# A change to a kernel

A Trainium2 kernel in raw Bass. Each change is traced through the code before it is run; then its result is given, and at the end why.

## The inputs

From the reference program:

~~~python
kernel_name = 'mk_xattn_seq_d2_seqx_r2_2a613f'
~~~

The reference program's inputs, by name, type and shape:

~~~text
x: float32 [2, 2048, 512]
ctx_1024: float32 [2, 77, 512]
mask_BxSxS2_ik0: int32 [2, 2048, 77]
L0_xattn_Wq: float32 [512, 512]
L0_xattn_bq: float32 [512]
L0_xattn_Wk: float32 [512, 512]
L0_xattn_bk: float32 [512]
L0_xattn_Wv: float32 [512, 512]
L0_xattn_bv: float32 [512]
L1_xattn_W_qkv: float32 [1536, 512]
L1_xattn_b_qkv: float32 [1536]
L1_xattn_W_o: float32 [512, 512]
L1_xattn_b_o: float32 [512]
L1_xattn_ln_gamma: float32 [512]
L1_xattn_ln_beta: float32 [512]
~~~

## The kernel

This version passes the check below. Parts that the changes do not touch are left out, as marked.

~~~python
from contextlib import ExitStack
import concourse.bass as bass
from concourse import mybir
F32 = mybir.dt.float32
F32R = mybir.dt.float32r
I32 = mybir.dt.int32
ALU = mybir.AluOpType
ACT = mybir.ActivationFunctionType
AX_X = mybir.AxisListType.X
BATCH, SEQ, DIM, KEYS = 2, 2048, 512, 77
HEADS = 16
HEAD_DIM = DIM // HEADS
P = 128
CH = DIM // P
GROUP_HEADS = P // HEAD_DIM
TILES = 4
BLOCK = TILES * P
BLOCKS = BATCH * SEQ // BLOCK
UNITS = BLOCKS * CH
GCOLS = GROUP_HEADS * KEYS
REST = HEAD_DIM
TAIL = KEYS - REST
AROWS = KEYS + TAIL
BROWS = KEYS + REST
QUERY = OUTPUT = 3 * CH + 2
NEG = -1000000000.0
LN_EPS = 1e-05
SCALE = 1.0 / float(HEAD_DIM) ** 0.5
TURN = 2 * CH
OUT_AT = {0: (0, 6), 1: (6, 14, 24), 2: (24, 28, 42), 3: (42, 44, 50, 52, 56)}
OUT_LAST = {0: (0, 4, 11), 1: (11, 14, 26), 2: (26, 28, 42)}
WARM = 8
Q = 32
PARTS = 3
PADDED = PARTS * Q
LEFT = KEYS - (PARTS - 1) * Q
PAIRS = GROUP_HEADS // 2
HALVES = 2
CT = 2 * P
PV = 512 - P
SPREADS = 7
LAST = BLOCKS - 1
def xattn_kernel(nc, xT, x, mask, ctxT, w0k, w0q, w0v, w1q, w1k, w1v, w1o, cols, rows, out):
    with ExitStack() as ctx:
        def sb(name, shape, dt=F32, stack=ctx):
            return stack.enter_context(nc.sbuf_tensor(name, shape, dt))
        def sem(name):
            return ctx.enter_context(nc.semaphore(name))
        with ExitStack() as prep:
            raw1 = sb("raw1", [P, CH, DIM], F32, prep)
            raw3 = sb("raw3", [P, CH, DIM], F32, prep)
            ctxT_sb = sb("ctxT_sb", [P, CH, BATCH * KEYS], F32, prep)
            v1T = sb("v1T", [P, CH, BATCH * KEYS], F32, prep)
            rest = sb("rest", [KEYS, BATCH, DIM], F32R, prep)
            v0T = sb("v0T", [P, CH, BATCH * KEYS], F32, prep)
            v0o = sb("v0o", [KEYS, BATCH, DIM], F32, prep)
            k0T = sb("k0T", [P, CH, BATCH * KEYS], F32, prep)
            raw0 = sb("raw0", [P, CH, DIM], F32, prep)
            bq0_wide = sb("bq0_wide", [P, CH, P], F32, prep)
            bo_sb = sb("bo_sb", [P, DIM], F32, prep)
            before_y = 4 * CH * BLOCK + (1 + 2) * GROUP_HEADS * PADDED * TILES
            taken = 3 * CH * DIM + 2 * BATCH * DIM + 4 * CH * BATCH * KEYS + CH * P + DIM
            sb("unused", [P, before_y - taken], F32, prep)
            raw2 = sb("raw2", [P, CH, DIM], F32, prep)
# ... lines 65 to 75 left out
        u_a = sb("u_a", [AROWS, BATCH, DIM], F32R)
        u_b = sb("u_b", [BROWS, BATCH, DIM], F32R)
# ... lines 78 to 108 left out
        ps_qo = ctx.enter_context(nc.psum_tensor("ps_qo", [P, 2, 512], F32))
        ps_hi = ctx.enter_context(nc.psum_tensor("ps_hi", [P, 2, 512], F32))
        ps_mid = ctx.enter_context(nc.psum_tensor("ps_mid", [P, 4, 512], F32))
        ps_q, ps_out = ps_qo[:, 0], ps_qo[:, 1]
        ps_s = [ps_mid[:, 0], ps_mid[:, 1], ps_hi[:, 0], ps_hi[:, 1]]
        ps_ab = ps_mid[:, 2:4]
        bank = [ps_q] + ps_s + [ps_mid[:, 2], ps_mid[:, 3], ps_out]
        last_out = bank[1:5]
        ld_ctx, ld_cols, ld_rows = sem("ld_ctx"), sem("ld_cols"), sem("ld_rows")
        ld_w0k, ld_w0q = [sem(f"ld_w0k{c}") for c in range(CH)], [sem(f"ld_w0q{c}") for c in range(CH)]
        ld_w0v, ld_w1q = sem("ld_w0v"), sem("ld_w1q")
        ld_w1k, ld_w1v, ld_w1o = sem("ld_w1k"), sem("ld_w1v"), sem("ld_w1o")
        ld_xT, ld_mask, ld_bo = sem("ld_xT"), sem("ld_mask"), sem("ld_bo")
        ld_x = [sem(f"ld_x{t}") for t in range(TILES)]
        ld_last = [sem(f"ld_last{t}") for t in range(TILES)]
        u_copied, v0_copied = sem("u_copied"), sem("v0_copied")
        u_stacked, v0_stacked, p0_stacked = [sem("u_stacked0"), sem("u_stacked1")], sem("v0_stacked"), sem("p0_stacked")
        v1_spread, pad_zero, half_done = sem("v1_spread"), sem("pad_zero"), sem("half_done")
        stored = [sem(f"stored{t}") for t in range(TILES)]
        mm_k0T, mm_a0, mm_c0, mm_v0T = sem("mm_k0T"), sem("mm_a0"), sem("mm_c0"), sem("mm_v0T")
        mm_v0, mm_u, mm_k1T, mm_v1T, mm_v1 = sem("mm_v0"), sem("mm_u"), sem("mm_k1T"), sem("mm_v1T"), sem("mm_v1")
        k0T_ready, v0T_ready, k1T_ready, v1T_ready = sem("k0T_ready"), sem("v0T_ready"), sem("k1T_ready"), sem("v1T_ready")
        wq_h_ready, wo_h_ready, u_h_ready = sem("wq_h_ready"), sem("wo_h_ready"), sem("u_h_ready")
        bk1_ready = sem("bk1_ready")
        a0_ready, c0_ready, bq0_ready, u_ready, v0o_ready = sem("a0_ready"), sem("c0_ready"), sem("bq0_ready"), sem("u_ready"), sem("v0o_ready")
        v0_h_ready, v0_ready = sem("v0_h_ready"), sem("v0_ready")
        v1_ready, wo_ready = sem("v1_ready"), sem("wo_ready")
# ... lines 136 to 148 left out
        add0_done, sel0_done, max0_done, sub0_done = sem("add0_done"), sem("sel0_done"), sem("max0_done"), sem("sub0_done")
# ... lines 150 to 152 left out
        def units(i, k):
            return TURN * i + k
        def pairs(i, k, a):
            return PAIRS * units(i, k) + a
        def heads(i, k, h):
            return GROUP_HEADS * TURN * i + GROUP_HEADS * k + h
        def blocks(i, b):
            return 2 * i + b
        def wait(eng, semaphore, count):
            if not (type(count) is int and count <= 0):
                eng.wait_ge(semaphore, count)
        def unit_exists(i, k):
            return type(i) is not int or 0 <= k < UNITS
        def is_last(i, b):
            return type(i) is int and b == LAST
        def block_exists(i, b):
            return type(i) is not int or 0 <= b < BLOCKS
        def slot(r, n):
            return (n - r) % PARTS if r < PARTS else n
        def in_two(ap):
            return ap.rearrange("p (u i r) -> p i u r", i=2, r=Q)
        def two_banks(banks):
            return banks[:, :, 0:CT].rearrange("p i (u r) -> p i u r", r=Q)
        def in_four(ap):
            return ap.rearrange("p (t i r) -> p i t r", t=TILES, r=Q)
        def four_banks(banks):
            return banks[:, :, PV:512].rearrange("p i (t r) -> p i t r", r=Q)
        def halved(k):
            return k < CH - 1 or k >= UNITS - 2
        def halved_ahead(k):
            return k if k < CH - 1 else CH - 1 + k - (UNITS - 2)
        def rows_of_context(k, ap):
            return in_two(ap) if halved(k) else in_four(ap)
        def banks_of_context(k):
            if k == UNITS - 1:
                return two_banks(ps_qo)
            return two_banks(ps_ab) if halved(k) else four_banks(ps_mid)
        def banks_of_p0(b):
            return ps_ab[0:KEYS, :, CT:2 * CT] if b == 1 else ps_ab[0:KEYS, :, 0:CT]
        def part3(a_h, a_l, b_h, b_l):
            return ((a_h, b_h), (a_l, b_h), (a_h, b_l))
        def f32(ap):
            return ap.bitcast(F32)
        def wide(ap, n):
            return ap.unsqueeze(2).to_broadcast([ap.shape[0], ap.shape[1], n])
        block = ctx.enter_context(nc.Block())
        @block.sync
        def _(sp):
# ... lines 201 to 207 left out
            sp.dma_start(raw3[:], w0v.rearrange("(c p) e -> p c e", p=P)).then_inc(ld_w0v, 16)
            sp.dma_start(raw2[:], w1q.rearrange("(c p) e -> p c e", p=P)).then_inc(ld_w1q, 16)
            sp.wait_ge(mm_k0T, CH)
            sp.dma_start(raw0[:], w1k.rearrange("(c p) e -> p c e", p=P)).then_inc(ld_w1k, 16)
# ... lines 212 to 214 left out
            sp.dma_start(raw1[:], w1v.rearrange("(c p) e -> p c e", p=P)).then_inc(ld_w1v, 16)
            def next_x(i, b, first, last):
                if not block_exists(i, b + 1):
                    return
                j = i + (b + 1) // 2
                wait(sp, xl_ready, CH * blocks(i, b) + last)
                wait(sp, l0_done, blocks(i, b + 1))
                sp.dma_start(x_raw[:, first:last].rearrange("p c t -> p (c t)"),
                             xT[(b + 1) % 2, j, :, first * BLOCK:last * BLOCK]).then_inc(ld_xT, 16)
            def next_mask(i, b):
                if not block_exists(i, b + 1):
                    return
                j = i + (b + 1) // 2
                wait(sp, sel0_done, blocks(i, b + 1))
                sp.dma_start(mask_sb[:].rearrange("p t k -> p (t k)"), mask[(b + 1) % 2, j]).then_inc(ld_mask, 16)
            def load_rows(i, b, t):
                if not block_exists(i, b) or is_last(i, b):
                    return
                wait(sp, stored[t], 16 * blocks(i, b - 1))
                sp.dma_start(y[:, b % 2, t, :], x[b % 2, TILES * (i + b // 2) + t]).then_inc(ld_x[t], 16)
            def load_last(k, t):
                sp.wait_ge(s_done, k + 1)
                sp.dma_start(last_y[:, t], x[LAST % 2, TILES * (LAST // 2) + t]).then_inc(ld_last[t], 16)
            def store(i, b, t):
                if not block_exists(i, b):
                    return
                wait(sp, beta_done, TILES * b + t + 1)
                sp.dma_start(out[b % 2, i + b // 2, t], y[:, b % 2, t, :]).then_inc(stored[t], 16)
            def move(to, frm, done):
                sp.dma_start(f32(to), f32(frm)).then_inc(done, 16)
            def stack_weights(a, b, own, done, remaining, count):
                sp.wait_ge(remaining, count)
                move(a[KEYS:AROWS, own], rest[0:TAIL, own], done)
                move(b[KEYS:BROWS, own], rest[TAIL:KEYS, own], done)
            def stack_probs(i, b):
                if not block_exists(i, b):
                    return
                wait(sp, p0h_ready, blocks(i, b) + 1)
                move(p0_a[KEYS:AROWS, b % 2], p0_a[0:TAIL, b % 2], p0_stacked)
                move(p0_b[KEYS:BROWS, b % 2], p0_a[TAIL:KEYS, b % 2], p0_stacked)
            stack_weights(u_a, u_b, slice(0, 1), u_stacked[0], u_ready, 1)
            sp.wait_ge(p0_stacked, 32)
            next_x(0, 0, 0, 2)
            next_x(0, 0, 2, CH)
            next_mask(0, 0)
            sp.dma_start(raw3[:], w1o.rearrange("(c p) e -> p c e", p=P)).then_inc(ld_w1o, 16)
            sp.dma_start(rows_sb[:].rearrange("p a d -> p (a d)"),
                         flat[:, 0:2 * DIM].to_broadcast([P, 2 * DIM])).then_inc(ld_rows, 16)
            stack_weights(v0_a, v0_b, slice(0, BATCH), v0_stacked, v0_ready, BATCH)
            def spread(to, n, frm, count):
                sp.dma_start(v1[to:to + count, :, n], v1[frm:frm + count, :, 0]).then_inc(v1_spread, 16)
# ... lines 266 to 272 left out
            spread(3 * Q, 2, 2 * Q, LEFT)
            def step(i, k):
                g, b = k % CH, k // CH
                if k == 2:
                    next_x(i, b + 1, 0, 2)
                    stack_probs(i, b + 1)
                    stack_weights(u_a, u_b, slice(1, 2), u_stacked[1], u_ready, 2)
                if k == CH:
                    sp.wait_ge(mm_u, BATCH)
                    sp.wait_ge(wq_ready, 2)
                    sp.wait_ge(wq_l_ready, 2)
                if g == 0:
                    wait(sp, s_done, units(i, k))
# ... lines 286 to 314 left out
            def store_last(t):
                sp.wait_ge(last_beta_done, t + 1)
                sp.dma_start(out[LAST % 2, LAST // 2, t], last_y[:, t, :]).then_inc(stored[t], 16)
# ... lines 318 to 328 left out
        def _(pool):
            def x_rest(i, b, c):
                if not block_exists(i, b):
                    return
                wait(pool, xh_ready, CH * blocks(i, b) + c + 1)
                nc.gpsimd.tensor_tensor(x_l[:, b % 2, c], x_raw[:, c], f32(x_h[:, b % 2, c]), ALU.subtract).then_inc(xl_ready, 1)
            nc.gpsimd.memset(ident[:], 0.0).then_inc(ident_zero, 1)
            pool.wait_ge(ident_zero, 1)
# ... lines 337 to 344 left out
            def wo_rest(c):
                pool.wait_ge(wo_h_ready, c + 1)
                nc.gpsimd.tensor_tensor(wo_l[:, c], raw3[:, c], f32(wo_h[:, c]), ALU.subtract).then_inc(wo_ready, 1)
            def scale_probs(i, k, h):
                if not unit_exists(i, k):
                    return
                wait(pool, rcp_done, heads(i, k, h) + 1)
                ap = prob[:, k % 2, :, h, 0:KEYS]
                nc.gpsimd.tensor_tensor(ap, ap, wide(rc[:, k % 2, h], KEYS), ALU.mult).then_inc(prob_done, 1)
            def root(i, b, h):
                if not block_exists(i, b):
                    return
                own = slice(2 * h, 2 * h + 2)
                wait(pool, var_done, 2 * blocks(i, b) + h + 1)
                nc.gpsimd.tensor_tensor(rs[:, own], ve[:, own], minus_half[:, own], ALU.pow).then_inc(rs_done, 1)
            def gamma(i, b, t):
                if not block_exists(i, b):
                    return
                wait(pool, z_done, TILES * blocks(i, b) + t + 1)
                nc.gpsimd.tensor_tensor(y[:, b % 2, t], y[:, b % 2, t], rows_sb[:, 0], ALU.mult).then_inc(gamma_done, 1)
            def beta(i, b, t):
                if not block_exists(i, b):
                    return
                wait(pool, gamma_done, TILES * blocks(i, b) + t + 1)
                nc.gpsimd.tensor_tensor(y[:, b % 2, t], y[:, b % 2, t], rows_sb[:, 1], ALU.add).then_inc(beta_done, 1)
            def affine(i, b, t):
                gamma(i, b, t)
                beta(i, b, t)
            def last_root(n):
                pool.wait_ge(last_ve_done, n + 1)
                nc.gpsimd.tensor_tensor(last_rs[:, n:n + 1], last_ve[:, n:n + 1], minus_half[:, 0:1], ALU.pow).then_inc(last_rs_done, 1)
# ... lines 376 to 405 left out
            def last_step():
                root(0, LAST - 1, 1)
                affine(0, LAST - 1, 1)
                affine(0, LAST - 1, 2)
                last_root(0)
                pool.wait_ge(last_beta_done, 1)
                gamma(0, LAST - 1, 3)
                last_root(1)
                pool.wait_ge(last_beta_done, 2)
                beta(0, LAST - 1, 3)
                last_root(2)
                last_root(3)
# ... lines 418 to 425 left out
        def _(act):
            act.dma_start(cols_sb[:].rearrange("p a c -> p (a c)"), cols).then_inc(ld_cols, 16)
            for c in range(1, CH, 2):
                act.dma_start(raw0[:, c], w0k.rearrange("(c p) e -> c p e", p=P)[c]).then_inc(ld_w0k[c], 16)
            def leave(banks, made, to, bias, ready, scale=1.0, first=0, last=CH):
                for c in range(first, last):
                    act.wait_ge(made, c // 2 + 1)
                    src = banks[c // 2][:, 0:2 * BATCH * KEYS].rearrange("p (e k) -> p e k", e=2)[:, c % 2]
                    nc.scalar.activation(to[:, c], src, ACT.Identity, bias=bias[:, c:c + 1], scale=scale).then_inc(ready, 1)
            def round_first_x():
                act.wait_ge(ld_xT, 16)
                for c in range(CH):
                    nc.scalar.activation(x_h[:, 0, c], x_raw[:, c], ACT.Copy).then_inc(xh_ready, 1)
            def exp0(i, b):
                if not block_exists(i, b):
                    return
                wait(act, sub0_done, blocks(i, b) + 1)
                nc.scalar.activation(m0[:], m0[:], ACT.Exp).then_inc(exp0_done, 1)
            def round_p0(i, b):
                if not block_exists(i, b):
                    return
                wait(act, p0t_done, blocks(i, b) + 1)
                nc.scalar.activation(p0_a[0:KEYS, b % 2].rearrange("p (i n) -> p i n", i=2), banks_of_p0(b), ACT.Copy).then_inc(p0h_ready, 1)
            def round_q(i, k):
                if not unit_exists(i, k):
                    return
                wait(act, q_done, units(i, k) + 1)
                nc.scalar.activation(q[:, k % 2], ps_q, ACT.Identity,
                                     bias=cols_sb[:, 3, k % CH:k % CH + 1]).then_inc(q_ready, 1)
            act.wait_ge(ld_cols, 16)
            nc.scalar.activation(bk1_scaled[:], cols_sb[:, 4], ACT.Copy, scale=SCALE).then_inc(bk1_ready, 1)
            for c in range(CH):
                act.wait_ge(mm_k0T, c + 1)
                nc.scalar.activation(k0T[:, c], bank[1 + c][:, 0:BATCH * KEYS], ACT.Identity,
                                     bias=cols_sb[:, 1, c:c + 1]).then_inc(k0T_ready, 1)
            round_first_x()
            def round_wq(first, last):
                act.wait_ge(ld_w1q, 16)
                for c in range(first, last):
                    nc.scalar.activation(wq_h[:, c], raw2[:, c], ACT.Copy).then_inc(wq_h_ready, 1)
            def round_u(b):
                act.wait_ge(mm_u, b + 1)
                nc.scalar.activation(u_a[0:KEYS, b], ps_out[0:KEYS, :], ACT.Copy).then_inc(u_h_ready, 1)
            round_wq(0, 2)
            leave(bank[3:5], mm_v0T, v0T, cols_sb[:, 2], v0T_ready, first=0, last=2)
            exp0(0, 0)
            leave(bank[3:5], mm_v0T, v0T, cols_sb[:, 2], v0T_ready, first=2, last=CH)
            round_wq(2, CH)
            round_u(0)
            round_p0(0, 0)
            act.wait_ge(p0h_ready, 1)
            act.dma_start(f32(p0_a[KEYS:AROWS, 0]), f32(p0_a[0:TAIL, 0])).then_inc(p0_stacked, 16)
            act.dma_start(f32(p0_b[KEYS:BROWS, 0]), f32(p0_a[TAIL:KEYS, 0])).then_inc(p0_stacked, 16)
            act.wait_ge(bk1_ready, 1)
            leave(bank[1:3], mm_k1T, k1T, bk1_scaled, k1T_ready, scale=SCALE)
            round_q(0, 0)
            def exps(i, k, h):
                if not unit_exists(i, k):
                    return
                wait(act, max_done, heads(i, k, h) + 1)
                wait(act, t_done, pairs(i, k - 2, h // 2) + 1)
                for t in range(TILES):
                    e = nc.scalar.activation(prob[:, k % 2, t, h, 0:KEYS], ps_s[h][:, t * KEYS:(t + 1) * KEYS], ACT.Exp,
                                             bias=mx[:, k % 2, h, t:t + 1], accum_out=sm[:, k % 2, h, t:t + 1])
                e.then_inc(exp_done, 1)
            def round_ct(i, k):
                if not unit_exists(i, k):
                    return
                wait(act, pv_done, units(i, k) + 1)
                nc.scalar.activation(rows_of_context(k, ct_h[:, k // CH % 2, k % CH]), banks_of_context(k), ACT.Copy).then_inc(cth_ready, 1)
            def round_x(i, b, first, last):
                if not block_exists(i, b):
                    return
                wait(act, ld_xT, 32 * blocks(i, b) + 16)
                wait(act, q_done, CH * blocks(i, b - 1))
                for c in range(first, last):
                    nc.scalar.activation(x_h[:, b % 2, c], x_raw[:, c], ACT.Copy).then_inc(xh_ready, 1)
            def normalise(i, b, t):
                if not block_exists(i, b):
                    return
                wait(act, nb_done, 2 * blocks(i, b) + t // 2 + 1)
                nc.scalar.activation(y[:, b % 2, t], y[:, b % 2, t], ACT.Identity, bias=nb[:, t:t + 1],
                                     scale=rs[:, t:t + 1]).then_inc(z_done, 1)
            def first_step(k):
                for h in range(GROUP_HEADS):
                    exps(0, k, h)
                    if k == 2 and h == 2:
                        round_p0(0, 1)
                if k == 2:
                    round_u(1)
                if k == 0:
                    for v in range(BATCH):
                        act.wait_ge(mm_v1, v + 1)
                        nc.scalar.activation(v1[0:KEYS, v, 0], bank[5 + v][0:KEYS, :], ACT.Copy).then_inc(v1_ready, 1)
                round_q(0, k + 1)
                if k == 0:
                    act.wait_ge(ld_w1o, 16)
                    for c in range(CH):
                        nc.scalar.activation(wo_h[:, c], raw3[:, c], ACT.Copy).then_inc(wo_h_ready, 1)
                if k == 1:
                    round_x(0, 1, 0, 2)
# ... lines 527 to 554 left out
            def last_step():
                round_ct(0, UNITS - 2)
                normalise(0, LAST - 1, 2)
                round_ct(0, UNITS - 1)
                normalise(0, LAST - 1, 3)
# ... lines 560 to 565 left out
        def _(dve):
            def layer0_leave(i, b):
                if not block_exists(i, b):
                    return
                n = blocks(i, b)
                v = slice(b % 2 * KEYS, (b % 2 + 1) * KEYS)
                wait(dve, l0_done, n + 1)
                nc.vector.tensor_tensor(m0[:], ps_out[:, 0:TILES * KEYS].rearrange("p (t k) -> p t k", k=KEYS),
                                        c0[:, v].unsqueeze(1).to_broadcast([P, TILES, KEYS]), ALU.add).then_inc(add0_done, 1)
            def layer0_negative(i, b):
                if not block_exists(i, b):
                    return
                wait(dve, ld_mask, 16 * (blocks(i, b) + 1))
                nc.vector.tensor_scalar(n0[:], mask_sb[:], 0.0, NEG, ALU.is_equal, ALU.mult).then_inc(neg0_done, 1)
            def layer0_mask(i, b):
                if not block_exists(i, b):
                    return
                n = blocks(i, b)
                wait(dve, add0_done, n + 1)
                wait(dve, neg0_done, n + 1)
                nc.vector.scalar_tensor_tensor(out=m0[:], in0=n0[:], scalar=0.0, in1=m0[:],
                                               op0=ALU.is_equal, op1=ALU.mult).then_inc(kept0_done, 1)
            def layer0_select(i, b):
                if not block_exists(i, b):
                    return
                n = blocks(i, b)
                wait(dve, kept0_done, n + 1)
                nc.vector.tensor_tensor(m0[:], m0[:], n0[:], ALU.add).then_inc(sel0_done, 1)
                wait(dve, sel0_done, n + 1)
                nc.vector.reduce_max(stat0[:, 0], m0[:], AX_X).then_inc(max0_done, 1)
            def layer0_shift(i, b):
                if not block_exists(i, b):
                    return
                n = blocks(i, b)
                wait(dve, max0_done, n + 1)
                nc.vector.tensor_tensor(m0[:], m0[:], wide(stat0[:, 0], KEYS), ALU.subtract).then_inc(sub0_done, 1)
            def layer0_probs(i, b):
                if not block_exists(i, b):
                    return
                n = blocks(i, b)
                wait(dve, exp0_done, n + 1)
                nc.vector.reduce_sum(stat0[:, 1], m0[:], AX_X).then_inc(sum0_done, 1)
                wait(dve, sum0_done, n + 1)
                nc.vector.reciprocal(stat0[:, 2], stat0[:, 1]).then_inc(rcp0_done, 1)
                wait(dve, rcp0_done, n + 1)
                nc.vector.tensor_tensor(m0[:], m0[:], wide(stat0[:, 2], KEYS), ALU.mult).then_inc(prob0_done, 1)
            def p0_rest(i, b):
                if not block_exists(i, b):
                    return
                wait(dve, p0h_ready, blocks(i, b) + 1)
                nc.vector.tensor_tensor(p0_b[0:KEYS, b % 2].rearrange("p (i n) -> p i n", i=2), banks_of_p0(b),
                                        f32(p0_a[0:KEYS, b % 2]).rearrange("p (i n) -> p i n", i=2),
                                        ALU.subtract).then_inc(p0l_ready, 1)
            nc.vector.memset(m0[:], 0.0).then_inc(warm_ready, 1)
            dve.wait_ge(ld_cols, 16)
            nc.vector.tensor_copy(bq0_wide[:], wide(cols_sb[:, 0], P)).then_inc(bq0_ready, 1)
            for c in range(CH):
                dve.wait_ge(mm_a0, c + 1)
                nc.vector.tensor_copy(a0[:, c], (bank[5:8] + bank[0:1])[c][:, 0:BATCH * KEYS]).then_inc(a0_ready, 1)
            dve.wait_ge(mm_c0, 1)
            nc.vector.tensor_copy(c0[:], bank[1][:, 0:BATCH * KEYS]).then_inc(c0_ready, 1)
            dve.wait_ge(c0_ready, 1)
            layer0_negative(0, 0)
            def wq_rest(c):
                dve.wait_ge(wq_h_ready, c + 1)
                nc.vector.tensor_tensor(wq_l[:, c], raw2[:, c], f32(wq_h[:, c]), ALU.subtract).then_inc(wq_ready, 1)
            def u_rest(b):
                dve.wait_ge(u_h_ready, b + 1)
                if b == 1:
                    dve.wait_ge(v0_stacked, 32)
                nc.vector.tensor_tensor(rest[:, b], ps_out[0:KEYS, :], f32(u_a[0:KEYS, b]), ALU.subtract).then_inc(u_ready, 1)
            def u_again(b):
                nc.vector.tensor_copy(u_b[0:KEYS, b], f32(u_a[0:KEYS, b])).then_inc(u_copied, 1)
            def v0_leave(b):
                dve.wait_ge(mm_v0, b + 1)
                nc.vector.tensor_tensor(v0o[:, b], bank[3 + b][0:KEYS, :], bo_sb[0:KEYS], ALU.add).then_inc(v0o_ready, 1)
            layer0_leave(0, 0)
            layer0_mask(0, 0)
            layer0_select(0, 0)
            layer0_shift(0, 0)
            wq_rest(0)
            layer0_probs(0, 0)
            wq_rest(1)
            u_rest(0)
            p0_rest(0, 0)
            u_again(0)
            dve.wait_ge(ld_bo, 16)
            v0_leave(0)
            v0_leave(1)
            for v in range(BATCH):
                dve.wait_ge(v0o_ready, v + 1)
                nc.vector.tensor_copy(v0_a[0:KEYS, v], v0o[:, v]).then_inc(v0_h_ready, 1)
                nc.vector.tensor_copy(v0_b[0:KEYS, v], v0o[:, v]).then_inc(v0_copied, 1)
            for v in range(BATCH):
                dve.wait_ge(v0_h_ready, v + 1)
                dve.wait_ge(u_stacked[0], 32)
                nc.vector.tensor_tensor(rest[:, v], v0o[:, v], f32(v0_a[0:KEYS, v]), ALU.subtract).then_inc(v0_ready, 1)
            def largest(i, k, h):
                if not unit_exists(i, k):
                    return
                wait(dve, s_done, units(i, k) + 1)
                nc.vector.reduce_max(mx[:, k % 2, h], ps_s[h][:, 0:TILES * KEYS].rearrange("p (t k) -> p t k", k=KEYS),
                                     AX_X, negate=True).then_inc(max_done, 1)
            def transposes(i, k, a):
                if not unit_exists(i, k):
                    return
                if k == 0 and a == 0:
                    dve.wait_ge(pad_zero, 1)
                own = slice(2 * a, 2 * a + 2)
                wait(dve, prob_done, heads(i, k, 2 * a + 1) + 1)
                wait(dve, pv_done, units(i, k))
                nc.vector.transpose(pt[:, own].rearrange("p h n t r -> p t (h n) r"),
                                    prob[:, k % 2, :, own].rearrange("p t h (n r) -> p t (h n) r", r=Q)).then_inc(t_done, 1)
            def inverse_sums(i, k, h):
                if not unit_exists(i, k):
                    return
                wait(dve, exp_done, heads(i, k, h) + 1)
                nc.vector.reciprocal(rc[:, k % 2, h], sm[:, k % 2, h]).then_inc(rcp_done, 1)
            def ct_rest(i, k):
                if not unit_exists(i, k):
                    return
                wait(dve, cth_ready, units(i, k) + 1)
                nc.vector.tensor_tensor(rows_of_context(k, ct_l[:, k // CH % 2, k % CH]), banks_of_context(k),
                                        rows_of_context(k, f32(ct_h[:, k // CH % 2, k % CH])), ALU.subtract).then_inc(ctl_ready, 1)
            def residual(i, b, t):
                if not block_exists(i, b):
                    return
                m = TILES * blocks(i, b) + t
                wait(dve, out_done, m + 1)
                wait(dve, ld_x[t], 16 * (blocks(i, b) + 1))
                nc.vector.tensor_tensor(y[:, b % 2, t], ps_out, y[:, b % 2, t], ALU.add).then_inc(y_done, 1)
            def statistics(i, b, t):
                if not block_exists(i, b):
                    return
                m = TILES * blocks(i, b) + t
                wait(dve, y_done, m + 1)
                nc.vector.bn_stats(bn6[:, t], y[:, b % 2, t]).then_inc(bn_done, 1)
            def variance(i, b, h):
                if not block_exists(i, b):
                    return
                n, own = 2 * blocks(i, b) + h, slice(2 * h, 2 * h + 2)
                for t in (2 * h, 2 * h + 1):
                    wait(dve, bn_done, TILES * blocks(i, b) + t + 1)
                    nc.vector.bn_aggr(mv[:, t], bn6[:, t]).then_inc(mv_done, 1)
                wait(dve, mv_done, 2 * (n + 1))
                nc.vector.tensor_scalar(ve[:, own], mv[:, own, 1], LN_EPS, None, ALU.add).then_inc(var_done, 1)
            def offset(i, b, h):
                if not block_exists(i, b):
                    return
                own = slice(2 * h, 2 * h + 2)
                wait(dve, rs_done, 2 * blocks(i, b) + h + 1)
                nc.vector.scalar_tensor_tensor(out=nb[:, own], in0=mv[:, own, 0], scalar=-1.0, in1=rs[:, own],
                                               op0=ALU.mult, op1=ALU.mult).then_inc(nb_done, 1)
            def values_leave(n):
                dve.wait_ge(mm_v1T, n + 1)
                src = bank[5 + n][:, 0:2 * BATCH * KEYS].rearrange("p (e k) -> p e k", e=2)
                nc.vector.tensor_tensor(v1T[:, 2 * n:2 * n + 2], src, wide(cols_sb[:, 5, 2 * n:2 * n + 2], BATCH * KEYS),
                                        ALU.add).then_inc(v1T_ready, 2)
            def first_step(k):
# ... lines 725 to 745 left out
                if k == 2:
                    layer0_probs(0, 1)
                    inverse_sums(0, k, 1)
                    transposes(0, k - 1, 0)
                    inverse_sums(0, k, 2)
                    transposes(0, k - 1, 1)
                    p0_rest(0, 1)
                    inverse_sums(0, k, 3)
                    u_rest(1)
                    u_again(1)
                if k == 3:
                    ct_rest(0, k - 2)
                    transposes(0, k - 1, 0)
                    inverse_sums(0, k, 1)
                    transposes(0, k - 1, 1)
                    inverse_sums(0, k, 2)
# ... lines 762 to 842 left out
            def last_residual(t):
                dve.wait_ge(last_open, t + 1)
                dve.wait_ge(ld_last[t], 16)
                nc.vector.tensor_tensor(last_out[t][:], last_out[t][:], last_y[:, t], ALU.add).then_inc(last_added, 1)
            def last_statistics(t):
                dve.wait_ge(out_done, TILES * LAST + t + 1)
                nc.vector.bn_stats(bn6[:, t], last_out[t][:]).then_inc(bn_done, 1)
            def last_moments(t):
                dve.wait_ge(bn_done, TILES * LAST + t + 1)
                nc.vector.bn_aggr(last_mv[:, t], bn6[:, t]).then_inc(last_mv_done, 1)
                dve.wait_ge(last_mv_done, t + 1)
                nc.vector.tensor_scalar(last_ve[:, t:t + 1], last_mv[:, t, 1:2], LN_EPS, None, ALU.add).then_inc(last_ve_done, 1)
            def last_gamma(t):
                nc.vector.scalar_tensor_tensor(out=last_y[:, t], in0=last_out[t], scalar=last_mv[:, t, 0:1],
                                               in1=rows_sb[:, 0], op0=ALU.subtract, op1=ALU.mult).then_inc(last_gamma_done, 1)
            def last_beta(t):
                dve.wait_ge(last_rs_done, t + 1)
                dve.wait_ge(last_gamma_done, t + 1)
                nc.vector.scalar_tensor_tensor(out=last_y[:, t], in0=last_y[:, t], scalar=last_rs[:, t:t + 1],
                                               in1=rows_sb[:, 1], op0=ALU.mult, op1=ALU.add).then_inc(last_beta_done, 1)
# ... lines 863 to 868 left out
        def _(pe):
            def project(banks, weights, moving, made, loaded, first=0, last=CH):
                for e in range(first, last):
                    if e % 2 == 0:
                        pe.wait_ge(loaded[e // 2], 16)
                    for c in range(CH):
                        mm = nc.tensor.matmul(banks[e // 2][:, (e % 2) * BATCH * KEYS:(e % 2 + 1) * BATCH * KEYS],
                                              weights[:, c, e * P:(e + 1) * P], moving[:, c],
                                              start=(c == 0), stop=(c == CH - 1))
                    if e % 2:
                        mm.then_inc(made, 1)
            def project_by_rows(banks, weights, moving, made, loaded, ready=None):
                for c in range(CH):
                    pe.wait_ge(loaded[c], 16)
                    if ready is not None:
                        pe.wait_ge(ready, c + 1)
                    for e in range(CH):
                        mm = nc.tensor.matmul(banks[e][:, 0:BATCH * KEYS], weights[:, c, e * P:(e + 1) * P], moving[:, c],
                                              start=(c == 0), stop=(c == CH - 1))
                        if c == CH - 1:
                            mm.then_inc(made, 1)
            def to_rows(to, src, b, made):
                for e in range(CH):
                    mm = nc.tensor.transpose(to[0:KEYS, e * P:(e + 1) * P], src[:, e, b * KEYS:(b + 1) * KEYS], ident[:])
                mm.then_inc(made, 1)
            def layer0(i, b, first=0, last=TILES):
                if not block_exists(i, b):
                    return
                if first == 0:
                    wait(pe, ld_xT, 32 * blocks(i, b) + 16)
                    wait(pe, add0_done, blocks(i, b))
                    wait(pe, y_done, TILES * blocks(i, b - 2))
                    if b == 1:
                        pe.wait_ge(u_ready, 1)
                for t in range(first, last):
                    for c in range(CH):
                        for r in range(0, P, HEAD_DIM):
                            mm = nc.tensor.matmul(ps_out[r:r + HEAD_DIM, t * KEYS:(t + 1) * KEYS],
                                                  x_raw[:, c, t * P + r:t * P + r + HEAD_DIM],
                                                  a0[:, c, b % 2 * KEYS:(b % 2 + 1) * KEYS],
                                                  start=(c == 0), stop=(c == CH - 1))
                if last == TILES:
                    mm.then_inc(l0_done, 1)
            def transpose0(i, b):
                if not block_exists(i, b):
                    return
                wait(pe, prob0_done, blocks(i, b) + 1)
                if b == 1:
                    pe.wait_ge(v1_ready, BATCH)
                    pe.wait_ge(ctl_ready, 1)
                else:
                    wait(pe, ctl_ready, CH * blocks(i, b) - 2)
                for t in range(TILES):
                    mm = nc.tensor.transpose(banks_of_p0(b)[:, t // 2, t % 2 * P:(t % 2 + 1) * P], m0[:, t], ident[:])
                mm.then_inc(p0t_done, 1)
            def query(i, k, first, last):
                if not unit_exists(i, k):
                    return
                b, g = k // CH, k % CH
                own = slice(g * P, (g + 1) * P)
                if first == 0:
                    wait(pe, q_ready, units(i, k))
                if k == CH and first <= 3 * CH < last:
                    pe.wait_ge(u_stacked[1], 32)
                    pe.wait_ge(u_copied, 2)
                for m in range(first, last):
                    if m < 2 * CH:
                        c = m // 2
                        if g == 0 and m % 2 == 0:
                            wait(pe, xh_ready, CH * blocks(i, b) + c + 1)
                        w, v = (wq_h, wq_l)[m % 2][:, c, own], x_h[:, b % 2, c]
                    elif m < 3 * CH:
                        c = m - 2 * CH
                        if g == 0:
                            wait(pe, xl_ready, CH * blocks(i, b) + c + 1)
                        w, v = wq_h[:, c, own], x_l[:, b % 2, c]
                    else:
                        if g == 0 and m == 3 * CH:
                            wait(pe, p0_stacked, 32 * (blocks(i, b) + 1))
                            wait(pe, p0l_ready, blocks(i, b) + 1)
                        w, v = ((u_a[:, b % 2, own], p0_a[:, b % 2]), (u_b[:, b % 2, own], p0_b[:, b % 2]))[m - 3 * CH]
                    mm = nc.tensor.matmul(ps_q, w, v, start=(m == 0), stop=(m == QUERY - 1))
                if last == QUERY:
                    mm.then_inc(q_done, 1)
            def scores(i, k):
                if not unit_exists(i, k):
# ... lines 955 to 960 left out
                for t in range(TILES):
                    for r in range(0, P, P // 2):
                        for h in range(GROUP_HEADS):
                            rows_of = slice(h * HEAD_DIM, (h + 1) * HEAD_DIM)
                            mm = nc.tensor.matmul(ps_s[h][r:r + P // 2, t * KEYS:(t + 1) * KEYS],
                                                  q[rows_of, k % 2, t * P + r:t * P + r + P // 2],
                                                  k1T[rows_of, g, b % 2 * KEYS:(b % 2 + 1) * KEYS], start=True, stop=True)
                mm.then_inc(s_done, 1)
            def context_tile(i, k, to, r, n):
                b, g = k // CH, k % CH
                depth = Q if n + 1 < PARTS else LEFT
                keys = slice(r * Q, r * Q + depth)
                for h in range(GROUP_HEADS):
                    own = slice(g * P + h * HEAD_DIM, g * P + (h + 1) * HEAD_DIM)
                    mm = nc.tensor.matmul(to[h * HEAD_DIM:(h + 1) * HEAD_DIM], v1[keys, b % 2, slot(r, n), own], pt[keys, h, n],
                                          start=(n == 0), stop=(n == PARTS - 1))
                return mm
# ... lines 978 to 1008 left out
            def stacked_values(b, own):
                return (p0_a[:, b % 2, own], v0_a[:, b % 2]), (p0_b[:, b % 2, own], v0_b[:, b % 2])
            def output(i, b, first, last):
                if not block_exists(i, b) or is_last(i, b):
                    return
                for n in range(first, last):
# ... lines 1015 to 1028 left out
                    if m == OUTPUT - 1:
                        mm.then_inc(out_done, 1)
            def last_output(t, first, last):
                own = slice(t * P, (t + 1) * P)
                if first == 0:
                    wait(pe, exp_done, GROUP_HEADS * (UNITS - 1) + t + 1)
                else:
                    wait(pe, last_added, t + 1)
                    wait(pe, ctl_ready, CH * LAST + (last - 3) // 3 + 1)
                for m in range(first, last):
                    if m < 2:
# ... lines 1040 to 1044 left out
                if first == 0:
                    mm.then_inc(last_open, 1)
                if last == OUTPUT:
                    mm.then_inc(out_done, 1)
            def last_step():
                k = UNITS - 1
# ... lines 1051 to 1074 left out
            for c in range(CH):
                mm = nc.tensor.matmul(bank[1][:, 0:BATCH * KEYS], bq0_wide[:, c], k0T[:, c], start=(c == 0), stop=(c == CH - 1))
            mm.then_inc(mm_c0, 1)
            pe.wait_ge(a0_ready, CH)
            layer0(0, 0)
            project(bank[3:5], raw3, ctxT_sb, mm_v0T, [ld_w0v, ld_w0v])
            pe.wait_ge(c0_ready, 1)
            def fold(b, first, last):
                for c in range(first, last):
                    mm = nc.tensor.matmul(ps_out[0:KEYS, :], v0T[:, c, b * KEYS:(b + 1) * KEYS], raw2[:, c],
                                          start=(c == 0), stop=(c == CH - 1))
                if last == CH:
                    mm.then_inc(mm_u, 1)
            project(bank[1:3], raw0, ctxT_sb, mm_k1T, [ld_w1k, ld_w1k], 0, 1)
            pe.wait_ge(ld_w1q, 16)
            pe.wait_ge(v0T_ready, CH)
            fold(0, 0, CH)
            pe.wait_ge(ident_ready, 1)
            transpose0(0, 0)
            pe.wait_ge(wq_ready, 2)
            query(0, 0, 0, 4)
            pe.wait_ge(wq_l_ready, 2)
            query(0, 0, 4, 3 * CH)
            for v in range(BATCH):
                to_rows(bank[3 + v], v0T, v, mm_v0)
            project(bank[1:3], raw0, ctxT_sb, mm_k1T, [ld_w1k, ld_w1k], 1, CH)
            pe.wait_ge(u_stacked[0], 32)
            pe.wait_ge(u_copied, 1)
            query(0, 0, 3 * CH, QUERY)
            pe.wait_ge(u_ready, 1)
            project(bank[5:7], raw1, ctxT_sb, mm_v1T, [ld_w1v, ld_w1v], 0, 1)
            pe.wait_ge(k1T_ready, CH)
            pe.wait_ge(v0o_ready, BATCH)
            def first_step(k):
# ... lines 1109 to 1115 left out
                    query(0, k + 1, 8, QUERY)
                    layer0(0, 1, 0, 2)
                if k == 1:
                    query(0, k + 1, 0, QUERY)
                    layer0(0, 1, 2, TILES)
                if k == 2:
                    pe.wait_ge(add0_done, 2)
                    fold(1, 0, CH)
                    query(0, k + 1, 0, 4)
                    transpose0(0, 1)
                    query(0, k + 1, 4, 10)
                if k == 3:
                    query(0, k + 1, 0, 10)
                if k > 0:
# ... lines 1130 to 1134 left out
            def step(i, k):
                g, b = k % CH, k // CH
                at = OUT_LAST if b == LAST else OUT_AT
                def part(n):
                    output(i, b - 1, at[g][n], at[g][n + 1])
                if k == CH:
                    pe.wait_ge(v0_stacked, 32)
                    pe.wait_ge(v0_copied, BATCH)
                scores(i, k)
# ... lines 1144 to 1186 left out
def kernel(**inputs):
# ... lines 1188 to 1190 left out
    def arr(name):
        return np.asarray(inputs[name])
# ... lines 1193 to 1208 left out
    aps = {n[3:]: nc.dram_tensor(n, a.shape, mybir.dt.from_np(a.dtype), kind="ExternalInput").ap() for n, a in arrays.items()}
    out = nc.dram_tensor("out_0", (BATCH, SEQ, DIM), F32, kind="ExternalOutput").ap()
# ... lines 1211 to 1215 left out
~~~

## The check

Each version is built for the chip and then run in the instruction-level simulator with its race detector on. The run must end, and the outputs must be finite and agree with the reference within bounds. A version can fail by a data race, a semaphore race, a deadlock, NaN or inf, wrong values, a read of memory that it has not written, or a refusal by the build. The simulator fills memory that was never written with NaN and refuses most reads of bytes that still belong to an earlier tile.

## Change 1, to the kernel above

~~~diff
--- before.py
+++ after.py
@@ -55,6 +55,7 @@
             v0T = sb("v0T", [P, CH, BATCH * KEYS], F32, prep)
             v0o = sb("v0o", [KEYS, BATCH, DIM], F32, prep)
             k0T = sb("k0T", [P, CH, BATCH * KEYS], F32, prep)
+            uT = k0T
             raw0 = sb("raw0", [P, CH, DIM], F32, prep)
             bq0_wide = sb("bq0_wide", [P, CH, P], F32, prep)
             bo_sb = sb("bo_sb", [P, DIM], F32, prep)
@@ -114,6 +115,7 @@
         ps_ab = ps_mid[:, 2:4]
         bank = [ps_q] + ps_s + [ps_mid[:, 2], ps_mid[:, 3], ps_out]
         last_out = bank[1:5]
+        rows_of_u = [bank[7], bank[5]]
         ld_ctx, ld_cols, ld_rows = sem("ld_ctx"), sem("ld_cols"), sem("ld_rows")
         ld_w0k, ld_w0q = [sem(f"ld_w0k{c}") for c in range(CH)], [sem(f"ld_w0q{c}") for c in range(CH)]
         ld_w0v, ld_w1q = sem("ld_w0v"), sem("ld_w1q")
@@ -122,10 +124,11 @@
         ld_x = [sem(f"ld_x{t}") for t in range(TILES)]
         ld_last = [sem(f"ld_last{t}") for t in range(TILES)]
         u_copied, v0_copied = sem("u_copied"), sem("v0_copied")
-        u_stacked, v0_stacked, p0_stacked = [sem("u_stacked0"), sem("u_stacked1")], sem("v0_stacked"), sem("p0_stacked")
+        u_stacked, v0_stacked, p0_stacked = sem("u_stacked"), sem("v0_stacked"), sem("p0_stacked")
         v1_spread, pad_zero, half_done = sem("v1_spread"), sem("pad_zero"), sem("half_done")
         stored = [sem(f"stored{t}") for t in range(TILES)]
         mm_k0T, mm_a0, mm_c0, mm_v0T = sem("mm_k0T"), sem("mm_a0"), sem("mm_c0"), sem("mm_v0T")
+        mm_uT, uT_ready = sem("mm_uT"), sem("uT_ready")
         mm_v0, mm_u, mm_k1T, mm_v1T, mm_v1 = sem("mm_v0"), sem("mm_u"), sem("mm_k1T"), sem("mm_v1T"), sem("mm_v1")
         k0T_ready, v0T_ready, k1T_ready, v1T_ready = sem("k0T_ready"), sem("v0T_ready"), sem("k1T_ready"), sem("v1T_ready")
         wq_h_ready, wo_h_ready, u_h_ready = sem("wq_h_ready"), sem("wo_h_ready"), sem("u_h_ready")
@@ -252,7 +255,7 @@
                 wait(sp, p0h_ready, blocks(i, b) + 1)
                 move(p0_a[KEYS:AROWS, b % 2], p0_a[0:TAIL, b % 2], p0_stacked)
                 move(p0_b[KEYS:BROWS, b % 2], p0_a[TAIL:KEYS, b % 2], p0_stacked)
-            stack_weights(u_a, u_b, slice(0, 1), u_stacked[0], u_ready, 1)
+            stack_weights(u_a, u_b, slice(0, BATCH), u_stacked, u_ready, BATCH)
             sp.wait_ge(p0_stacked, 32)
             next_x(0, 0, 0, 2)
             next_x(0, 0, 2, CH)
@@ -276,7 +279,6 @@
                 if k == 2:
                     next_x(i, b + 1, 0, 2)
                     stack_probs(i, b + 1)
-                    stack_weights(u_a, u_b, slice(1, 2), u_stacked[1], u_ready, 2)
                 if k == CH:
                     sp.wait_ge(mm_u, BATCH)
                     sp.wait_ge(wq_ready, 2)
@@ -465,17 +467,24 @@
                     nc.scalar.activation(wq_h[:, c], raw2[:, c], ACT.Copy).then_inc(wq_h_ready, 1)
             def round_u(b):
                 act.wait_ge(mm_u, b + 1)
-                nc.scalar.activation(u_a[0:KEYS, b], ps_out[0:KEYS, :], ACT.Copy).then_inc(u_h_ready, 1)
+                nc.scalar.activation(u_a[0:KEYS, b], rows_of_u[b][0:KEYS, :], ACT.Copy).then_inc(u_h_ready, 1)
+            def uT_leave(n):
+                act.wait_ge(mm_uT, n + 1)
+                src = bank[5 + n][:, 0:2 * BATCH * KEYS].rearrange("p (e k) -> p e k", e=2)
+                nc.scalar.activation(uT[:, 2 * n:2 * n + 2], src, ACT.Copy).then_inc(uT_ready, 1)
             round_wq(0, 2)
             leave(bank[3:5], mm_v0T, v0T, cols_sb[:, 2], v0T_ready, first=0, last=2)
             exp0(0, 0)
             leave(bank[3:5], mm_v0T, v0T, cols_sb[:, 2], v0T_ready, first=2, last=CH)
             round_wq(2, CH)
-            round_u(0)
+            uT_leave(0)
+            uT_leave(1)
             round_p0(0, 0)
             act.wait_ge(p0h_ready, 1)
             act.dma_start(f32(p0_a[KEYS:AROWS, 0]), f32(p0_a[0:TAIL, 0])).then_inc(p0_stacked, 16)
             act.dma_start(f32(p0_b[KEYS:BROWS, 0]), f32(p0_a[TAIL:KEYS, 0])).then_inc(p0_stacked, 16)
+            round_u(0)
+            round_u(1)
             act.wait_ge(bk1_ready, 1)
             leave(bank[1:3], mm_k1T, k1T, bk1_scaled, k1T_ready, scale=SCALE)
             round_q(0, 0)
@@ -511,8 +520,6 @@
                     exps(0, k, h)
                     if k == 2 and h == 2:
                         round_p0(0, 1)
-                if k == 2:
-                    round_u(1)
                 if k == 0:
                     for v in range(BATCH):
                         act.wait_ge(mm_v1, v + 1)
@@ -631,9 +638,7 @@
                 nc.vector.tensor_tensor(wq_l[:, c], raw2[:, c], f32(wq_h[:, c]), ALU.subtract).then_inc(wq_ready, 1)
             def u_rest(b):
                 dve.wait_ge(u_h_ready, b + 1)
-                if b == 1:
-                    dve.wait_ge(v0_stacked, 32)
-                nc.vector.tensor_tensor(rest[:, b], ps_out[0:KEYS, :], f32(u_a[0:KEYS, b]), ALU.subtract).then_inc(u_ready, 1)
+                nc.vector.tensor_tensor(rest[:, b], rows_of_u[b][0:KEYS, :], f32(u_a[0:KEYS, b]), ALU.subtract).then_inc(u_ready, 1)
             def u_again(b):
                 nc.vector.tensor_copy(u_b[0:KEYS, b], f32(u_a[0:KEYS, b])).then_inc(u_copied, 1)
             def v0_leave(b):
@@ -646,9 +651,11 @@
             wq_rest(0)
             layer0_probs(0, 0)
             wq_rest(1)
+            p0_rest(0, 0)
             u_rest(0)
-            p0_rest(0, 0)
+            u_rest(1)
             u_again(0)
+            u_again(1)
             dve.wait_ge(ld_bo, 16)
             v0_leave(0)
             v0_leave(1)
@@ -658,7 +665,7 @@
                 nc.vector.tensor_copy(v0_b[0:KEYS, v], v0o[:, v]).then_inc(v0_copied, 1)
             for v in range(BATCH):
                 dve.wait_ge(v0_h_ready, v + 1)
-                dve.wait_ge(u_stacked[0], 32)
+                dve.wait_ge(u_stacked, 32)
                 nc.vector.tensor_tensor(rest[:, v], v0o[:, v], f32(v0_a[0:KEYS, v]), ALU.subtract).then_inc(v0_ready, 1)
             def largest(i, k, h):
                 if not unit_exists(i, k):
@@ -751,8 +758,6 @@
                     transposes(0, k - 1, 1)
                     p0_rest(0, 1)
                     inverse_sums(0, k, 3)
-                    u_rest(1)
-                    u_again(1)
                 if k == 3:
                     ct_rest(0, k - 2)
                     transposes(0, k - 1, 0)
@@ -928,9 +933,6 @@
                 own = slice(g * P, (g + 1) * P)
                 if first == 0:
                     wait(pe, q_ready, units(i, k))
-                if k == CH and first <= 3 * CH < last:
-                    pe.wait_ge(u_stacked[1], 32)
-                    pe.wait_ge(u_copied, 2)
                 for m in range(first, last):
                     if m < 2 * CH:
                         c = m // 2
@@ -1079,27 +1081,24 @@
             layer0(0, 0)
             project(bank[3:5], raw3, ctxT_sb, mm_v0T, [ld_w0v, ld_w0v])
             pe.wait_ge(c0_ready, 1)
-            def fold(b, first, last):
-                for c in range(first, last):
-                    mm = nc.tensor.matmul(ps_out[0:KEYS, :], v0T[:, c, b * KEYS:(b + 1) * KEYS], raw2[:, c],
-                                          start=(c == 0), stop=(c == CH - 1))
-                if last == CH:
-                    mm.then_inc(mm_u, 1)
             project(bank[1:3], raw0, ctxT_sb, mm_k1T, [ld_w1k, ld_w1k], 0, 1)
             pe.wait_ge(ld_w1q, 16)
             pe.wait_ge(v0T_ready, CH)
-            fold(0, 0, CH)
+            project(bank[5:7], raw2, v0T, mm_uT, [ld_w1q, ld_w1q])
             pe.wait_ge(ident_ready, 1)
             transpose0(0, 0)
             pe.wait_ge(wq_ready, 2)
             query(0, 0, 0, 4)
+            pe.wait_ge(uT_ready, 2)
+            for v in range(BATCH):
+                to_rows(rows_of_u[v], uT, v, mm_u)
             pe.wait_ge(wq_l_ready, 2)
             query(0, 0, 4, 3 * CH)
             for v in range(BATCH):
                 to_rows(bank[3 + v], v0T, v, mm_v0)
             project(bank[1:3], raw0, ctxT_sb, mm_k1T, [ld_w1k, ld_w1k], 1, CH)
-            pe.wait_ge(u_stacked[0], 32)
-            pe.wait_ge(u_copied, 1)
+            pe.wait_ge(u_stacked, 32)
+            pe.wait_ge(u_copied, BATCH)
             query(0, 0, 3 * CH, QUERY)
             pe.wait_ge(u_ready, 1)
             project(bank[5:7], raw1, ctxT_sb, mm_v1T, [ld_w1v, ld_w1v], 0, 1)
@@ -1119,8 +1118,6 @@
                     query(0, k + 1, 0, QUERY)
                     layer0(0, 1, 2, TILES)
                 if k == 2:
-                    pe.wait_ge(add0_done, 2)
-                    fold(1, 0, CH)
                     query(0, k + 1, 0, 4)
                     transpose0(0, 1)
                     query(0, k + 1, 4, 10)
~~~

### Trace

1. The hunks, in order.
- `uT = k0T`: a second name for the SBUF buffer `k0T`, shape [128, 4, 154].
- `rows_of_u = [bank[7], bank[5]]`: PSUM views.
- `u_stacked` becomes one semaphore, and `mm_uT` and `uT_ready` are added.
- SP: one `stack_weights(u_a, u_b, slice(0, BATCH), u_stacked, u_ready, BATCH)` replaces two calls.
- ACT: `round_u` reads `rows_of_u[b]`. `uT_leave` is new, reading banks 5 and 6 and writing `uT`. `round_u(0)` moves after the p0 DMAs, and `round_u(1)` joins it from step k = 2.
- DVE: `u_rest` reads `rows_of_u[b]` and drops its `v0_stacked` wait. `p0_rest(0, 0)` moves ahead of both `u_rest` calls, and `u_again(1)` moves up. The wait before `v0_ready` is renamed. The calls in `first_step` go.
- PE: `query` drops its waits for k == CH. `fold` is replaced by `project(bank[5:7], raw2, v0T, mm_uT, ...)` and `to_rows(rows_of_u[v], uT, v, mm_u)`. The wait before the last query part becomes `u_copied` BATCH, and `fold(1, ...)` with its `add0_done` wait goes.

2. Bank numbers. `bank = [ps_q] + ps_s + [ps_mid[:, 2], ps_mid[:, 3], ps_out]`, so bank 5 is `ps_mid[:, 2]`, bank 6 is `ps_mid[:, 3]` and bank 7 is `ps_out`. `ps_ab = ps_mid[:, 2:4]` is therefore the same two banks, 5 and 6. `banks_of_p0(0)` is `ps_ab[0:KEYS, :, 0:CT]`, columns 0 to 255 of both, partitions 0 to 76.

3. Is the alias `uT = k0T` safe? `k0T` is read by the a0 matmuls (partly left out) and by the printed c0 loop. Both precede the new `project` on PE, whose last matmul increments `mm_uT`. `uT_leave` waits `mm_uT` >= n + 1. The Trainium skill's TensorE page states that matmuls start and complete in program order, so the old reads are over. The alias holds.

4. Is the arithmetic of the new path right? For e, `project` computes the sum over c of `raw2[:, c, e*P:(e+1)*P].T @ v0T[:, c]`, which is [128, 154], a transposed u for both batches. The even e goes to columns 0 to 153 and the odd e to 154 to 307. `uT_leave(n)` takes 308 columns as two e blocks into `uT[:, 2n:2n+2]`. `to_rows` transposes [128, 77] to [77, 128] for each e, giving [77, 512]. The shapes and values agree with the removed `fold`.

5. May `project(bank[5:7], ...)` overwrite the a0 results in banks 5 and 6? DVE copies a0 from `bank[5:8] + bank[0:1]`, and PE has passed `pe.wait_ge(a0_ready, CH)`. That line closes it.

6. Does PE leave banks 5 and 6 alone until ACT has taken uT out? The PE order after the project is `pe.wait_ge(ident_ready, 1)`, `transpose0(0, 0)`, `wq_ready` >= 2, `query(0, 0, 0, 4)`, and only then `pe.wait_ge(uT_ready, 2)`. `transpose0(0, 0)` waits `prob0_done` >= 1. Its other wait is `ctl_ready` at CH * 0 - 2 = -2, which `wait` skips. It then writes `banks_of_p0(0)[:, t // 2, ...]`: t = 0, 1 go to bank 5 columns 0 to 255, and t = 2, 3 to bank 6 columns 0 to 255. `uT_leave(0)` reads bank 5 columns 0 to 307 and `uT_leave(1)` the same of bank 6, on 128 partitions. The bytes overlap on partitions 0 to 76.

7. Could `prob0_done` or `ident_ready` order them indirectly? `prob0_done` comes from DVE's `layer0_probs(0, 0)`, after `exp0_done`, which ACT's `exp0(0, 0)` raises before the second `leave`, `round_wq(2, CH)` and `uT_leave`. DVE's `wq_rest(0)` ahead of it needs `wq_h_ready` 1, from `round_wq(0, 2)`, also earlier. So neither follows `uT_leave`. `ident_ready` is raised in lines partly left out, but those lines are unchanged and cannot name the new `uT_ready`. The next thing ACT raises after `uT_leave` is `p0h_ready`, which itself waits `p0t_done` from these transposes. No increment that follows an ACT read of uT can therefore reach PE before `transpose0`. The read and the overwrite are unordered: a race in banks 5 and 6, where PE write and ACT read may also collide in bank and quadrant, which the Trainium skill's PSUM page names as an error.

8. Is bank 5 free when `to_rows(rows_of_u[1], uT, 1, mm_u)` writes all 512 columns of it? Besides the `xh_ready` waits inside `query(0, 0, 0, 4)`, the waits between `transpose0(0, 0)` and it are `wq_ready` 2 and `uT_ready` 2. The p0 rows in bank 5 are read by ACT's `round_p0(0, 0)`, placed after `uT_leave(1)`, and by DVE's `p0_rest(0, 0)`, placed after `wq_rest(1)`. Neither `p0h_ready` nor `p0l_ready` is awaited by PE there; `p0l_ready` is first awaited in `query` at m == 3 * CH, later. So the transposes into bank 5 are unordered with both readers: a second fault of the same kind.

9. Is `ps_out` free for `to_rows(rows_of_u[0], ...)`? Its reader is `layer0_leave(0, 0)`. `prob0_done` follows it through `add0_done`, `kept0_done` and the later DVE chain, and PE passed `prob0_done`. That closes bank 7.

10. Do the waits make a cycle? ACT reaches `round_u` after `p0h_ready`, which needs `p0t_done`, issued earlier on PE. `u_rest(0)` and `u_rest(1)` follow `u_h_ready` 1 and 2, and `u_ready` reaches 2. SP then moves two slices, 32 on `u_stacked`, and PE passes `u_stacked` 32 and `u_copied` 2. SP's `p0_stacked` >= 32 is met by ACT's own two DMAs. No cycle shows.

11. Is `project(bank[5:7], raw1, ...)` safe with `u_ready` >= 1 only? `u_stacked` 32 needs SP to have passed `u_ready` 2, so both `u_rest` reads are finished. Is `rest` safe without the `v0_stacked` wait? `u_rest(1)` now precedes the v0 writes on DVE, and those wait `u_stacked` 32, after SP's reads of both slices. Both orders are carried by semaphores.

12. Weighing. Steps 6 and 7 give a write after read on PSUM banks 5 and 6 with no ordering, present on every schedule as an unordered pair; step 8 gives a second. Corrupted values could also follow from them, but the race detector has the conflict first. The forecast is a data race between `transpose0(0, 0)` on PE and `uT_leave` on ACT.

Verdict before the run: it fails with a data race (chance of passing: 4 in 100).

### Result

The version failed with a data race.

~~~text
PsumBankConflict: PSUM bank conflict (core 0): Activation READ(ps_mid) and the earlier PE WRITE(ps_mid) both use PSUM bank 6, partitions 0-31, and nothing orders them: the earlier instruction is PE instruction #146 and engine Activation is only synchronized with PE instructions through #136.
Prior Instruction I-3346 :  PE Matmult out=[dt.float32@ps_mid_set+1152:[[2048, 77], [1, 128]]] in=[dt.float32@ident_set:[[128, 128], [1, 128]], dt.float32@m0_set+77:[[308, 128], [1, 77]]] start_tensor_calc=True stop_tensor_calc=True is_transpose=True tile_size=(128, 128) tile_position=(0, 0) 
Current Instruction I-830 : ACT Activation wait:S[mm_uT]>=1 out=[dt.float32@k0T_set:[[616, 128], [1, 308]]] in=[dt.float32@ps_mid_set+1024:[[2048, 128], [1, 308]], 0, 1, 0] func=ActivationFunctionType.Copy  update:S[uT_ready]++1
~~~

## Trying a fix

Steps 6 and 7 found it: PE instruction #146 is a `transpose0(0, 0)` write to bank 6; Activation, waiting `mm_uT` for the 308-column read in `uT_leave`, knows PE only through #136. Step 8 names bank 5's twin slip, mended too.

~~~diff
--- before.py
+++ after.py
@@ -1086,9 +1086,10 @@
             pe.wait_ge(v0T_ready, CH)
             project(bank[5:7], raw2, v0T, mm_uT, [ld_w1q, ld_w1q])
+            pe.wait_ge(uT_ready, 2)
             pe.wait_ge(ident_ready, 1)
             transpose0(0, 0)
             pe.wait_ge(wq_ready, 2)
             query(0, 0, 0, 4)
-            pe.wait_ge(uT_ready, 2)
+            pe.wait_ge(p0l_ready, 1)
             for v in range(BATCH):
                 to_rows(rows_of_u[v], uT, v, mm_u)
~~~

`uT_ready` 2 puts both ACT reads before `transpose0(0, 0)`. `p0l_ready` 1 follows `p0h_ready` 1, so both p0 readers precede `to_rows` into bank 5. Neither wait closes a cycle, since ACT reaches `uT_leave` without these transposes and `p0_rest` precedes `u_rest`. The remaining risk is SBUF reuse of `rest` or `k0T`, whose overlaying buffers are left out, now that DVE no longer waits `v0_stacked`. A pass is likely. Chance of passing: 80 in 100.

The patched version passed the check.

The run confirms that both waits together pass; it tested neither alone, and the patched version was not run on a chip. The patch cures the fault and keeps the change. The first try's "write to bank 6" and "bank 5's twin" mix two counts: the message's bank 6 is the code's `bank[5]`. The `bank[7]` transposes wait for `p0l_ready` needlessly. By the printed waits, banks 3 and 4 were another place for the result that `uT_leave` reads; the second wait would still be needed for `rows_of_u[1]` in bank 5.

## Why change 1 failed

The rule is the message's, and the Trainium skill's PSUM page agrees: two engines in one bank and quadrant must be ordered by a semaphore. Before the change, `fold` left u in `ps_out`, outside `ps_ab`, so `a0_ready` alone freed the banks for `transpose0(0, 0)`. A chip could be harmed: the transposed u in the banks can be overwritten before ACT has read it, or the accesses can collide.

The trace in hindsight. Steps 6 and 7 decided it. The bytes recount: columns 0 to 255 written on partitions 0 to 76, columns 0 to 307 read on 128.

Step 8's second fault, `to_rows` into bank 5 against the p0 readers, is not in the message, and no run had the first wait without the second; the code supports it. Step 7 rested partly on left-out lines for `ident_ready`; the message's missing order settles that. Step 3 leaned on left-out a0 lines; the patched version keeps the alias and passed, so the simulator does not object. It also passed with `u_rest` no longer waiting for `v0_stacked`, so the risk that the forecast named did not show.

To carry over. When a new intermediate result is put into PSUM banks, list the uses of those banks before and after it, under their other names too, such as `ps_ab` for banks 5 and 6. Check that each access by one engine is ordered against those of another in the same bank and quadrant, by a wait that stands ahead of the later access; the wait may be direct or through another engine.
